# A change to a kernel

A Trainium2 kernel in raw Bass for eight cores. Each change is traced through the code before it is run; then its result is given, and at the end why.

## The inputs

From the reference program:

~~~python
kernel_name = 'mk_sandwich_d1_jaxref_1024_3c224f'
def setup_inputs(seed: int = 0):
    np.random.seed(seed)
    _w = jnp.asarray
    def _L0_attn_setup():
        import jax, jax.numpy as jnp
        import numpy as np
        D_MODEL = 1024
        NUM_HEADS = 16
        D_K = D_MODEL // NUM_HEADS
        key = jax.random.key(seed)
        ks = jax.random.split(key, 9)
        s = 1.0 / np.sqrt(D_MODEL)
        x = jax.random.normal(ks[0], (2, 2048, D_MODEL), dtype=jnp.float32)
        Wq = jax.random.uniform(ks[1], (D_MODEL, D_MODEL), jnp.float32, -s, s)
        bq = jax.random.uniform(ks[2], (D_MODEL,), jnp.float32, -s, s)
        Wk = jax.random.uniform(ks[3], (D_MODEL, D_MODEL), jnp.float32, -s, s)
        bk = jax.random.uniform(ks[4], (D_MODEL,), jnp.float32, -s, s)
        Wv = jax.random.uniform(ks[5], (D_MODEL, D_MODEL), jnp.float32, -s, s)
        bv = jax.random.uniform(ks[6], (D_MODEL,), jnp.float32, -s, s)
        Wo = jax.random.uniform(ks[7], (D_MODEL, D_MODEL), jnp.float32, -s, s)
        bo = jax.random.uniform(ks[8], (D_MODEL,), jnp.float32, -s, s)
        return {'x': x, 'Wq': Wq, 'bq': bq, 'Wk': Wk, 'bk': bk, 'Wv': Wv, 'bv': bv, 'Wo': Wo, 'bo': bo}
    _L0_attn_in = _L0_attn_setup()
    def _L0_ffn_setup():
        import jax, jax.numpy as jnp
        import numpy as np
        DIM = 1024
        HIDDEN = 3072
        SCALE = 1.0 / 127.0
        def _dequant(w_int, dtype):
            return w_int.astype(dtype) * jnp.asarray(SCALE, dtype)
        key = jax.random.key(seed)
        k_x, k_g, k_u, k_d = jax.random.split(key, 4)
        x = jax.random.normal(k_x, (4, 2048, DIM), dtype=jnp.float32)
        w_gate = jax.random.randint(k_g, (HIDDEN, DIM), -127, 128, dtype=jnp.int32)
        w_up = jax.random.randint(k_u, (HIDDEN, DIM), -127, 128, dtype=jnp.int32)
        w_down = jax.random.randint(k_d, (DIM, HIDDEN), -127, 128, dtype=jnp.int32)
        return {'x': x, 'w_gate': w_gate, 'w_up': w_up, 'w_down': w_down}
    _L0_ffn_in = _L0_ffn_setup()
    _d = {
        "L0_attn_x": _L0_attn_in["x"],
        "L0_attn_Wq": _L0_attn_in["Wq"],
        "L0_attn_bq": _L0_attn_in["bq"],
        "L0_attn_Wk": _L0_attn_in["Wk"],
        "L0_attn_bk": _L0_attn_in["bk"],
        "L0_attn_Wv": _L0_attn_in["Wv"],
        "L0_attn_bv": _L0_attn_in["bv"],
        "L0_attn_Wo": _L0_attn_in["Wo"],
        "L0_attn_bo": _L0_attn_in["bo"],
        "L0_ffn_w_gate": _L0_ffn_in["w_gate"],
        "L0_ffn_w_up": _L0_ffn_in["w_up"],
        "L0_ffn_w_down": _L0_ffn_in["w_down"],
    }
    _x0 = _d["L0_attn_x"]
    _d["L0_attn_x"] = jax.random.normal(jax.random.fold_in(jax.random.key(seed), 1), (32, 2048, 1024), dtype=_x0.dtype)
    del _x0
    return _d
~~~

## The kernel

This version passes the check below. Parts that the changes do not touch are left out, as marked.

~~~python
import contextlib
import numpy as np
import concourse.bass as bass
import concourse.mybir as mybir
from concourse.bass_utils import run_bass_kernel_spmd
F32 = mybir.dt.float32
BF16 = mybir.dt.bfloat16
I32 = mybir.dt.int32
AF = mybir.ActivationFunctionType
ALU = mybir.AluOpType
D = 1024
S = 2048
NSEQ = 4
FF = 3072
EPS = 1e-5
QSC = 1.0 / 127.0
NPAIR = 8
NHC = FF // 128
RING = 5
NST = 6
VW = 132
OW = 66
KVW = 2048 + 512 + 16 * VW
NGAP = 128
class Plan:
    def __init__(self, nseq):
        self.nblk = 4 * nseq
        self.items = []
        self.bank = {}
        self.bank_was = {}
        self.bank_now = {}
        self.lnb = {}
        self.lnb_was = {}
        self.lnb_now = {}
        self.of = {}
        self.of_was = {}
        self.of_now = {}
        self.st = {}
        self.st_was = {}
        self.st_now = {}
        self.ring_key = []
        self.ring_no = {}
        self.ring_was = {}
        self.ring_slot = {}
        self.stores_at = {}
        self.res_at = {}
        self.cast_step = {}
        self.nk = 0
        self.nv = 0
        self.kno = {}
        self.vno = {}
    def add(self, *item):
        self.items.append(item)
        return item
    def take_bank(self, item, b):
        self.bank[item] = b
        self.bank_was[item] = self.bank_now.get(b)
        self.bank_now[b] = item
    def take_st(self, item):
        k = len(self.st) % NST
        self.st[item] = k
        self.st_was[item] = self.st_now.get(k)
        self.st_now[k] = item
def resident(kind, blk):
    return kind in "kvq" and blk <= 4
def make_plan(nseq):
    p = Plan(nseq)
    nblk = p.nblk
    npairs = nblk * NPAIR
    fill = {"banks": [6, 7, 4, 5, 0, 1, 2, 3], "i": 0}
    open_bank = [None]
    def next_bank():
        b = fill["banks"][fill["i"] % len(fill["banks"])]
        fill["i"] += 1
        return next_bank() if b == open_bank[0] else b
    tasks = []
    def pump(n):
        for _ in range(n):
            if not tasks:
                return
            task = tasks.pop(0)
            if next(task["gen"], None) is None:
                task["done"] = True
            else:
                tasks.insert(min(1, len(tasks)), task)
    def start_task(gen):
        task = {"gen": gen, "done": False}
        tasks.append(task)
        return task
    def advance(task):
        made = next(task["gen"], None)
        if made is None:
            task["done"] = True
            tasks.remove(task)
        return made != 0
    def ensure(task):
        while not task["done"]:
            assert advance(task), "a task waits for a tile that is still held"
    units_left = {}
    ring = {"loaded": 0, "free": [(sl, None) for sl in range(RING)], "uses": [0] * RING}
    def load_units():
        while ring["loaded"] < len(p.ring_key) and ring["free"]:
            n = ring["loaded"]
            sl, p.ring_was[n] = ring["free"].pop(0)
            ring["uses"][sl] += 1
            p.ring_slot[n] = (sl, ring["uses"][sl])
            p.add("ring", n)
            ring["loaded"] += 1
    last_res = [None]
    def unit_done(key, item):
        if resident(key[0], key[1]):
            last_res[0] = item
            return
        assert p.ring_no[key] < ring["loaded"], "a unit is used before it is loaded"
        units_left[key] -= 1
        if units_left[key] == 0:
            ring["free"].append((p.ring_slot[p.ring_no[key]][0], item))
            load_units()
    lnb_held = [False] * 3
    lnb_sets = {1: [0, 1, 2], 3: [1, 2]}
    def lnb_free(which):
        free = [sl for sl in lnb_sets[which] if not lnb_held[sl]]
        return free[0] if free else None
    def lnb_take(item, sl):
        lnb_held[sl] = True
        p.lnb[item] = sl
        p.lnb_was[item] = p.lnb_now.get(sl)
    def lnb_give(sl, item):
        lnb_held[sl] = False
        p.lnb_now[sl] = item
    def xin_load(n):
        if n < 4 * nblk:
            p.add("xin", n)
    ln1_tasks = {}
    def ln1_task(blk, t4):
        n = 4 * blk + t4
        if t4 >= 2:
            ensure(ln1_tasks[blk][t4 - 2])
        p.take_st(p.add("ln1a", n))
        yield 1
        while lnb_free(1) is None or (t4 > 0 and not ln1_tasks[blk][t4 - 1]["done"]):
            yield 0
        lnb_take(("ln1b", n), lnb_free(1))
        p.add("ln1b", n)
        xin_load(n + 2)
    def ln1_start(blk):
        for t4 in range(4):
            ln1_tasks[blk][t4] = start_task(ln1_task(blk, t4))
    def tr1(blk, t4):
        def go():
            ensure(ln1_tasks[blk][t4])
            item = ("tr1", 4 * blk + t4)
            p.take_bank(item, next_bank())
            p.add(*item)
            lnb_give(p.lnb[("ln1b", 4 * blk + t4)], item)
        return go, ()
    def kq(kind, blk, oc):
        key = (kind, blk, oc // 2)
        def go():
            item = (kind, blk, oc)
            p.take_bank(item, next_bank())
            unit_done(key, item)
            p.kno[item] = p.nk
            p.nk += 1
            p.add(*item)
        return go, (key,)
    def v(blk, n, t4):
        keys = (("v", blk, 2 * n), ("v", blk, 2 * n + 1))
        def go():
            item = ("v", blk, n, t4)
            p.take_bank(item, next_bank())
            for key in keys:
                unit_done(key, item)
            p.vno[item] = p.nv
            p.nv += 1
            p.add(*item)
        return go, keys
    of_task = [None] * 3
    of_busy = [False] * 3
    of_n = [0]
    def of_take(who):
        sl = of_n[0] % 3
        of_n[0] += 1
        while of_busy[sl]:
            assert advance(of_task[sl]), "a norm cannot go on"
        of_busy[sl] = True
        p.of[who] = sl
        p.of_was[who] = p.of_now.get(sl)
    def of_give(who):
        of_busy[p.of[who]] = False
        p.of_now[p.of[who]] = who
    lno_tasks = {}
    def xr_load(n):
        if n < 4 * nblk:
            p.add("xr", n)
# ... lines 196 to 212 left out
    def o(blk, t4, n):
        keys = (("o", blk, 2 * n), ("o", blk, 2 * n + 1))
        def go():
            item = ("o", blk, t4, n)
            p.take_bank(item, next_bank())
            for key in keys:
                unit_done(key, item)
            who = ("o", 4 * blk + t4)
            if n == 0:
                of_take(who)
            p.add(*item)
            if n == 1:
                lno_tasks[4 * blk + t4] = start_task(lno_task(blk, t4))
                of_task[p.of[who]] = lno_tasks[4 * blk + t4]
        return go, keys
    def tr3(blk, t4):
        def go():
            n = 4 * blk + t4
            ensure(lno_tasks[n])
            p.take_bank(("tr3", n), next_bank())
            p.add("tr3", n)
            lnb_give(p.lnb[("lno4", n)], ("tr3", n))
        return go, ()
    def gu(blk, hc, which):
        key = ("g", blk, hc)
        def go():
            item = ("gu"[which], blk, hc)
            p.take_bank(item, next_bank())
            unit_done(key, item)
            p.add(*item)
        return go, (key,)
    fin_tasks = {}
    def fin_task(blk, t4):
        n = 4 * blk + t4
        p.take_st(p.add("fin1", n))
        yield 1
        p.add("fin2", n)
        of_give(("f", n))
        yield 1
        p.add("fin3", n)
# ... lines 253 to 255 left out
        def piece(n, third):
            def go():
                if third == 0:
                    state["b"] = next_bank()
                    p.take_bank(("d", n4, n), state["b"])
                    if n == 0:
                        if t4 >= 2:
                            ensure(fin_tasks[n4 - 2])
                        of_take(("f", n4))
                        p.add("xf", n4)
                open_bank[0] = state["b"] if third < 2 else None
                p.add("d", n4, n, third)
                if third == 2 and n == 1:
                    fin_tasks[n4] = start_task(fin_task(blk, t4))
                    of_task[p.of[("f", n4)]] = fin_tasks[n4]
            return go, ()
        return [piece(n, third) for n in range(2) for third in range(3)]
    def kv_load(P):
        if P < npairs:
            p.stores_at[P] = (p.nk, p.nv)
            p.add("kv", P)
    def tr_a(P):
        p.take_bank(("trA", P), next_bank())
        p.add("trA", P)
    def qk_step(i):
        p.add("qk", i)
    def pv_step(i):
        P = i // 8
        p.add("pv", i)
        if i % 8 == 7:
            kv_load(P + 2)
            p.add("epi", P)
    def t1_list(blk):
        ln1_tasks[blk] = [None] * 4
        return [tr1(blk, t4) for t4 in range(4)]
    def spread(into, extra, lo, hi):
        out = list(into)
        for k in reversed(range(len(extra))):
            out.insert(lo + (k + 1) * (hi - lo) // len(extra), extra[k])
        return out
    def k_list(blk):
        return [kq("k", blk, oc) for oc in range(8)]
    def q_list(blk):
        return [kq("q", blk, oc) for oc in range(8)]
    def v_list(blk):
        return [v(blk, n, t4) for n in range(2) for t4 in range(4)]
    def kv_list(blk):
        return [c for pair in zip(k_list(blk), v_list(blk)) for c in pair]
    pro = t1_list(0) + kv_list(0)
    for blk in range(1, 4):
        pro = spread(pro, t1_list(blk), len(pro) - 8, len(pro))
        if blk == 1:
            pro += q_list(0)
        pro += kv_list(blk)
    pro_end = q_list(1)
    phases = []
    for b in range(nblk):
        place = {}
        def lay(chunks, g0, g1):
            for k, c in enumerate(chunks):
                place.setdefault(g0 + k * (g1 - g0) // len(chunks), []).append(c)
        if b == 0:
            lay(t1_list(4), 2, 10)
            lay(k_list(4) + q_list(4) + v_list(4), 10, 80)
            lay(q_list(2) + q_list(3), 80, NGAP - 4)
        else:
            gus = [gu(b - 1, hc, which) for hc in range(NHC) for which in range(2)]
            ol = [[o(b - 1, t, n) for n in range(2)] for t in range(4)]
# ... lines 324 to 341 left out
                g = lay_at[24 + 2 * t] if b >= 2 else free[16 + 2 * t]
                place.setdefault(g, []).append(t3[t])
        if 5 <= b + 5 < nblk:
            lay(t1_list(b + 5), 104, NGAP)
        phases.append(place)
    last = nblk - 1
    post = []
# ... lines 349 to 355 left out
        for _, keys in chunks:
# ... lines 357 to 361 left out
                    p.ring_no[key] = len(p.ring_key)
                    p.ring_key.append(key)
                units_left[key] += 1
    xin_load(0)
    xin_load(1)
    for u in range(4):
        p.add("res", "k", u)
    ln1_start(0)
    for t4 in range(2):
        ensure(ln1_tasks[0][t4])
    p.add("vobias")
    for u in range(4):
        p.add("res", "v", u)
    for t4 in range(2):
        pro.pop(0)[0]()
        ensure(ln1_tasks[0][t4 + 2])
    for u in range(4):
        p.add("res", "q", u)
    for n, c in enumerate(pro):
        if n in (2, 30, 50):
            ln1_start(1 + (2, 30, 50).index(n))
        c[0]()
        pump(1)
    kv_load(0)
    kv_load(1)
    lnb_sets[1] = [0]
    if nblk > 4:
        ln1_start(4)
    for c in pro_end:
        c[0]()
        pump(1)
    parks = [("park", k, u) for k in "kvq" for u in range(4)]
    late_casts = ([("cast", "o", u) for u in range(4)] + [("cast", "g", u) for u in range(NHC)]
                  + [("castd", u) for u in range(12)])
    fill["banks"] = [6, 7]
    p.attn_was = [p.bank_now.get(b) for b in range(6)]
    late_tr = []
    qk_step(0)
    for b in range(nblk):
        for ss in range(64):
# ... lines 402 to 404 left out
            for part in range(2):
# ... lines 406 to 411 left out
                    load_units()
                    xr_load(0)
                    xr_load(1)
                if late_casts and (gap % 6 == 0 if b else gap < 4 or gap % 6 == 0):
                    item = late_casts.pop(0)
                    p.res_at[item] = last_res[0]
                    p.cast_step[item] = i
                    p.add(*item)
                if parks and gap % 8 == 6:
                    p.add(*parks.pop(0))
                if gap % 16 == 2 and i >= 8:
                    late_tr.append(i // 8 - 1)
# ... lines 424 to 438 left out
COUNTS = {
# ... lines 440 to 447 left out
def tally(items):
    now = {}
    at = {}
    for item in items:
        counts = COUNTS.get(item[0], {})
        if item[0] == "d" and item[3] == 2:
            counts = {"fill": 1, "aev": 1}
        for name, n in counts.items():
            now[name] = now.get(name, 0) + n
            at[(name, item)] = now[name]
    return at
class Waits:
    def __init__(self, e):
        self.e = e
        self.seen = {}
    def wait_ge(self, sem, value):
        if self.seen.get(sem.name, 0) < value:
            self.e.wait_ge(sem, value)
            self.seen[sem.name] = value
def build_program(nseq=NSEQ):
    nblk = 4 * nseq
    plan = make_plan(nseq)
    items = plan.items
    at = tally(items)
    nc = bass.Bass("TRN2", target_bir_lowering=False)
    dram = lambda n, shp, d, kind="Internal": nc.dram_tensor(n, shp, d, kind=kind).ap()
    X = dram("x", [nseq * S, D], F32, "ExternalInput")
    OUT = dram("out", [nseq * S, D], F32, "ExternalOutput")
    WSRC = {k: dram("w" + k, [4, 128, 2048], F32, "ExternalInput") for k in "kqvo"}
    WGU = dram("wgu", [NHC, 128, 2048], I32, "ExternalInput")
    WDN = dram("wdn", [128, NHC * D], I32, "ExternalInput")
    BKT = dram("bkt", [128, 8], F32, "ExternalInput")
    BQT = dram("bqt", [128, 8], F32, "ExternalInput")
    BV = dram("bv", [1, D], F32, "ExternalInput")
    BO = dram("bo", [1, D], F32, "ExternalInput")
    WBF = {k: dram("w" + k + "_bf", [4, 128, 2048], BF16) for k in "kqvo"}
    WBF["g"] = dram("wgu_bf", [NHC, 128, 2048], BF16)
    KD = dram("k_d", [nseq * NPAIR, 128, S], BF16)
    VD = dram("v_d", [nseq * NPAIR, 128, 16 * VW], BF16)
    QD = dram("q_d", [nblk * NPAIR, 128, 512], BF16)
    X1D = dram("x1_d", [nseq * S, D], F32)
    es = contextlib.ExitStack()
    sb = lambda n, shp, d: es.enter_context(nc.sbuf_tensor(n, shp, d)).ap()
    sem = lambda n: es.enter_context(nc.semaphore(n))
# ... lines 492 to 499 left out
    ln3_t = sb("ln3_t", [128, 8 * 512], BF16)
    kv_t = sb("kv_t", [128, 2 * KVW], BF16)
    xin = sb("xin", [128, 2 * D], F32)
    lnb = sb("lnb", [128, 3 * D], BF16)
    xr = sb("xr", [128, 2 * D], F32)
    xf = sb("xf", [128, 2 * D], F32)
    of_t = sb("of_t", [128, 3 * D], F32)
    kst = sb("kst", [128, 2 * 512], BF16)
    vst = sb("vst", [128, 2 * 4 * VW], BF16)
# ... lines 509 to 511 left out
    bkt = sb("bkt_s", [128, 8], F32)
    bqt = sb("bqt_s", [128, 8], F32)
# ... lines 514 to 521 left out
    ps = es.enter_context(nc.psum_tensor("ps", [128, 4096], F32)).ap()
    ps_bf = ps.bitcast(BF16)
    bank = lambda b: ps[:, 512 * b:512 * (b + 1)]
    s_iota = sem("iota_made")
    s_const = sem("constants_made")
    s_bk = sem("bk_loaded")
    s_bq = sem("bq_loaded")
    s_bv = sem("bv_loaded")
    s_bo = sem("bo_loaded")
    s_res = {(k, u): sem("res_%s%d" % (k, u)) for k in "kvq" for u in range(4)}
    s_cast = {(k, u): sem("cast_%s%d" % (k, u)) for k in "kvqo" for u in range(4)}
    s_cast.update({("g", u): sem("cast_g%d" % u) for u in range(NHC)})
    s_wd = [sem("wd_loaded%d" % u) for u in range(12)]
    s_ring = [sem("ring_loaded%d" % i) for i in range(RING)]
    s_xin = [sem("x_loaded%d" % i) for i in range(2)]
    s_xr = [sem("xr_loaded%d" % i) for i in range(2)]
    s_xf = [sem("xf_loaded%d" % i) for i in range(2)]
    s_kst = [sem("kq_stored%d" % i) for i in range(2)]
    s_vst = [sem("v_stored%d" % i) for i in range(2)]
    s_x1s = [sem("x1_stored%d" % i) for i in range(2)]
    s_out = [sem("out_stored%d" % i) for i in range(2)]
    s_kv = [sem("kv_loaded%d" % i) for i in range(2)]
    s_fill = sem("product_made")
# ... lines 545 to 553 left out
    s_ap = sem("norm_applied")
# ... lines 555 to 558 left out
    def wait_bank(w, item):
        was = plan.bank_was[item]
        if was is None:
            return
        if was[0] == "scores":
            w.wait_ge(s_exp, 128 * nblk - 1 + was[1])
        elif was[0] in dve_kinds:
            w.wait_ge(s_dev, at[("dev", was)])
        else:
            w.wait_ge(s_aev, at[("aev", was + (2,) if was[0] == "d" else was)])
    def wait_of(w, who):
        was = plan.of_was[who]
        if was is None:
            return
        if was[0] == "o":
            w.wait_ge(s_x1, at[("x1", ("lno2", was[1]))])
        else:
            w.wait_ge(s_fin, at[("fin", ("fin2", was[1]))])
    def wait_st(w, item):
        was = plan.st_was[item]
        if was is None:
            return
        if was[0] == "ln1a":
            w.wait_ge(s_ap, at[("ap", ("ln1b", was[1]))])
        elif was[0] == "lno1":
            w.wait_ge(s_pool, at[("pool", was)])
        elif was[0] == "lno3":
            w.wait_ge(s_ap, at[("ap", ("lno4", was[1]))])
        else:
            w.wait_ge(s_fin, at[("fin", ("fin3", was[1]))])
    def wait_unit(w, key):
        kind, blk, u = key
        if resident(kind, blk):
            w.wait_ge(s_res[(kind, u)], 16)
        else:
            sl, use = plan.ring_slot[plan.ring_no[key]]
            w.wait_ge(s_ring[sl], 16 * use)
    res_col = {"k": 0, "v": 4 * 2048, "q": 8 * 2048}
    def unit_ap(key):
        kind, blk, u = key
        if resident(kind, blk):
            c0 = res_col[kind] + u * 2048
            return wd_t[:, c0:c0 + 2048]
        s0 = plan.ring_slot[plan.ring_no[key]][0] * 2048
        return ring[:, s0:s0 + 2048]
    def ln1_fm(blk):
        if 1 <= blk <= 3:
            return h_t[:, (blk - 1) * 4096:blk * 4096]
        return ln1_t
    def of_ap(who):
        sl = plan.of[who]
        return of_t[:, sl * D:(sl + 1) * D]
    stat = lambda item: mv[:, 2 * plan.st[item]:2 * plan.st[item] + 2]
    mean_of = lambda item: mv[:, 2 * plan.st[item]:2 * plan.st[item] + 1]
    var_of = lambda item: mv[:, 2 * plan.st[item] + 1:2 * plan.st[item] + 2]
    ve_of = lambda item: rs[:, 2 * plan.st[item]:2 * plan.st[item] + 1]
    rstd_of = lambda item: rs[:, 2 * plan.st[item] + 1:2 * plan.st[item] + 2]
    half = lambda t, n: t[:, (n % 2) * D:(n % 2 + 1) * D]
    def sync_program(e):
        w = Waits(e)
        e.dma_start(out=bkt, in_=BKT).then_inc(s_bk, 16)
        e.dma_start(out=bqt, in_=BQT).then_inc(s_bq, 16)
        for item in items:
            kind = item[0]
            if kind == "xin":
                n = item[1]
                if n >= 2:
                    w.wait_ge(s_ap, at[("ap", ("ln1b", n - 2))])
                e.dma_start(out=half(xin, n), in_=X[128 * n:128 * n + 128, :]).then_inc(
                    s_xin[n % 2], 16)
            elif kind == "park":
                _, k, u = item
                c0 = res_col[k] + u * 2048
# ... lines 632 to 634 left out
            elif kind == "ring":
                n = item[1]
                k, _, u = plan.ring_key[n]
                if plan.ring_was[n] is not None:
                    w.wait_ge(s_fill, at[("fill", plan.ring_was[n])])
                w.wait_ge(s_cast[(k, u)], 16)
                sl = plan.ring_slot[n][0]
                e.dma_start(out=ring[:, sl * 2048:(sl + 1) * 2048], in_=WBF[k][u]).then_inc(
                    s_ring[sl], 16)
            elif kind in ("k", "q"):
                _, blk, oc = item
                sl = plan.kno[item] % 2
                if kind == "k":
                    g = blk % 4
                    dst = KD[(blk // 4) * NPAIR + oc][:, g * 512:(g + 1) * 512]
                else:
                    dst = QD[blk * NPAIR + oc]
                w.wait_ge(s_aev, at[("aev", item)])
                e.dma_start(out=dst, in_=kst[:, sl * 512:(sl + 1) * 512]).then_inc(
                    s_kst[sl], 16)
            elif kind == "v":
                _, blk, n, t4 = item
                sl = plan.vno[item] % 2
                kt = 4 * (blk % 4) + t4
                p0 = (blk // 4) * NPAIR + 4 * n
                dst = VD[p0:p0 + 4, :, kt * VW:(kt + 1) * VW].rearrange("j p c -> p j c")
                w.wait_ge(s_dev, at[("dev", item)])
                e.dma_start(out=dst, in_=vst[:, sl * 4 * VW:(sl + 1) * 4 * VW].rearrange(
                    "p (j c) -> p j c", c=VW)).then_inc(s_vst[sl], 16)
            elif kind == "kv":
                P = item[1]
# ... lines 666 to 668 left out
                src = (blk // 4) * NPAIR + pr
                if P >= 2:
                    w.wait_ge(s_pv, 16 * (P - 1))
                nk, nv = plan.stores_at[P]
                for j in range(2):
                    w.wait_ge(s_kst[j], 16 * ((nk + 1 - j) // 2))
                    w.wait_ge(s_vst[j], 16 * ((nv + 1 - j) // 2))
                e.dma_start(out=kv_t[:, base:base + 2048], in_=KD[src]).then_inc(s_kv[sl], 16)
                e.dma_start(out=kv_t[:, base + 2048:base + 2560],
                            in_=QD[P]).then_inc(s_kv[sl], 16)
                e.dma_start(out=kv_t[:, base + 2560:base + KVW],
                            in_=VD[src]).then_inc(s_kv[sl], 16)
            elif kind == "xr":
                n = item[1]
                if n >= 2:
                    w.wait_ge(s_x1s[n % 2], 16 * (n // 2))
                    w.wait_ge(s_ap, at[("ap", ("lno4", n - 2))])
                e.dma_start(out=half(xr, n), in_=X[128 * n:128 * n + 128, :]).then_inc(
                    s_xr[n % 2], 16)
            elif kind == "lno2":
                n = item[1]
                w.wait_ge(s_x1, at[("x1", item)])
                e.dma_start(out=X1D[128 * n:128 * n + 128, :], in_=half(xr, n)).then_inc(
                    s_x1s[n % 2], 16)
            elif kind == "xf":
                n = item[1]
                if n >= 2:
                    w.wait_ge(s_out[n % 2], 16 * (n // 2))
                w.wait_ge(s_x1s[n % 2], 16 * (n // 2 + 1))
                e.dma_start(out=half(xf, n), in_=X1D[128 * n:128 * n + 128, :]).then_inc(
                    s_xf[n % 2], 16)
            elif kind == "fin3":
                n = item[1]
                w.wait_ge(s_fin, at[("fin", item)])
                e.dma_start(out=OUT[128 * n:128 * n + 128, :], in_=half(xf, n)).then_inc(
                    s_out[n % 2], 16)
        for j in range(2):
            w.wait_ge(s_out[j], 16 * 2 * nblk)
    def tensor_program(e):
        w = Waits(e)
        def transposes(item, slot):
            b = plan.bank[item]
            for c in range(8):
                t = e.transpose(ps_bf[:, 1024 * b + 128 * c:1024 * b + 128 * (c + 1)],
                                lnb[:, slot * D + 128 * c:slot * D + 128 * (c + 1)], ident)
            t.then_inc(s_fill, 1)
        for item in items:
# ... lines 716 to 791 left out
            elif kind == "qk":
                i = item[1]
                P = i // 8
# ... lines 795 to 813 left out
            elif kind == "pv":
                i = item[1]
                P = i // 8
# ... lines 817 to 838 left out
            elif kind == "trA":
                P = item[1]
# ... lines 841 to 848 left out
    def scalar_program(e):
        w = Waits(e)
        for item in items:
            kind = item[0]
            if kind == "tr1":
# ... lines 854 to 859 left out
                elif blk > 4:
                    w.wait_ge(s_fill, at[("fill", ("q", blk - 1, 7))])
                    w.wait_ge(s_fill, at[("fill", ("v", blk - 1, 1, 3))])
                e.activation(
                    ln1_fm(blk).rearrange("p (c t) -> p c t", t=512)[:, :, 128 * t4:128 * t4 + 128],
                    ps_bf[:, 1024 * b:1024 * (b + 1)].rearrange("p (c t) -> p c t", t=128),
                    AF.Copy).then_inc(s_aev, 1)
            elif kind in ("k", "q"):
                oc = item[2]
                m = plan.kno[item]
                sl = m % 2
                w.wait_ge(s_fill, at[("fill", item)])
                w.wait_ge(s_bk, 16)
                w.wait_ge(s_bq, 16)
                if m >= 2:
                    w.wait_ge(s_kst[sl], 16 * (m // 2))
                e.activation(kst[:, sl * 512:(sl + 1) * 512], bank(plan.bank[item]), AF.Identity,
                             bias=(bkt if kind == "k" else bqt)[:, oc:oc + 1]).then_inc(s_aev, 1)
            elif kind == "g":
                _, blk, hc = item
                sl = hc % 2
                w.wait_ge(s_fill, at[("fill", item)])
                was = ("u", blk, hc - 2) if hc >= 2 else ("u", blk - 1, NHC - 2 + hc)
                if ("dev", was) in at:
# ... lines 884 to 902 left out
    def vector_program(e):
        w = Waits(e)
        def statistics(item, src):
            k = plan.st[item]
            wait_st(w, item)
            e.bn_stats(bst[:, 12 * k:12 * k + 6], src[:, 0:512])
            e.bn_stats(bst[:, 12 * k + 6:12 * k + 12], src[:, 512:1024]).then_inc(s_bn, 1)
            w.wait_ge(s_bn, at[("bn", item)] - 1)
            e.bn_aggr(stat(item), bst[:, 12 * k:12 * k + 12].rearrange(
                "p (g x) -> p g x", x=6)).then_inc(s_bn, 1)
        w.wait_ge(s_iota, 2)
        e.tensor_tensor(ident, iot_p, iot_c, ALU.is_equal).then_inc(s_const, 1)
        e.memset(nhalf, -0.5).then_inc(s_const, 1)
        e.memset(vst, 1.0).then_inc(s_const, 1)
        for item in items:
            kind = item[0]
            if kind == "ln1a":
                n = item[1]
                w.wait_ge(s_xin[n % 2], 16 * (n // 2 + 1))
                statistics(item, half(xin, n))
            elif kind == "ln1b":
                n = item[1]
                sl = plan.lnb[item]
                st = ("ln1a", n)
                w.wait_ge(s_pool, at[("pool", st)])
                if plan.lnb_was[item] is not None:
                    w.wait_ge(s_fill, at[("fill", plan.lnb_was[item])])
                e.tensor_scalar(lnb[:, sl * D:(sl + 1) * D], half(xin, n), mean_of(st),
                                rstd_of(st), ALU.subtract, ALU.mult).then_inc(s_ap, 1)
            elif kind == "v":
                n = item[2]
                m = plan.vno[item]
                sl = m % 2
                w.wait_ge(s_fill, at[("fill", item)])
                w.wait_ge(s_bv, 16)
                w.wait_ge(s_const, 3)
                if m >= 2:
                    w.wait_ge(s_vst[sl], 16 * (m // 2))
                heads = lambda a: a.rearrange("p (x c) -> p x c", c=64)
                dst = vst[:, sl * 4 * VW:(sl + 1) * 4 * VW].rearrange(
                    "p (x c) -> p x c", c=OW)[:, :, 0:64]
                e.tensor_tensor(dst, heads(bank(plan.bank[item])),
                                heads(bvb[:, n * 512:(n + 1) * 512]), ALU.add).then_inc(s_dev, 1)
            elif kind == "o":
                _, blk, t4, n = item
                who = ("o", 4 * blk + t4)
                w.wait_ge(s_fill, at[("fill", item)])
                w.wait_ge(s_bo, 16)
                wait_of(w, who)
# ... lines 952 to 977 left out
            elif kind == "tr3":
                n = item[1]
                blk, t4 = n // 4, n % 4
                b = plan.bank[item]
                w.wait_ge(s_fill, at[("fill", item)])
                if blk > 0:
                    w.wait_ge(s_fill, at[("fill", ("u", blk - 1, NHC - 1))])
                e.tensor_copy(
                    ln3_t.rearrange("p (c t) -> p c t", t=512)[:, :, 128 * t4:128 * t4 + 128],
                    ps_bf[:, 1024 * b:1024 * (b + 1)].rearrange(
                        "p (c t) -> p c t", t=128)).then_inc(s_dev, 1)
# ... lines 989 to 1007 left out
            elif kind == "epi":
                P = item[1]
# ... lines 1010 to 1022 left out
            elif kind == "trA":
                P = item[1]
# ... lines 1025 to 1048 left out
    def gpsimd_program(e):
        w = Waits(e)
        def rstd(item, scale, first):
            w.wait_ge(s_bn, at[("bn", item)])
            w.wait_ge(s_const, 2)
            e.tensor_scalar(ve_of(item), var_of(item), scale, EPS, ALU.mult,
                            ALU.add).then_inc(s_pool, 1)
            w.wait_ge(s_pool, first)
            e.tensor_tensor(rstd_of(item), ve_of(item), nhalf, ALU.pow).then_inc(s_pool, 1)
        e.iota(iot_p, [[0, 128]], channel_multiplier=1,
               allow_small_or_imprecise_dtypes=True).then_inc(s_iota, 1)
        e.iota(iot_c, [[1, 128]], channel_multiplier=0,
               allow_small_or_imprecise_dtypes=True).then_inc(s_iota, 1)
        for item in items:
            kind = item[0]
            if kind == "res":
                _, k, u = item
                c0 = res_col[k] + u * 2048
                e.dma_start(out=wd_t[:, c0:c0 + 2048], in_=WSRC[k][u]).then_inc(s_res[(k, u)], 16)
            elif kind == "vobias":
                e.dma_start(out=bvb, in_=BV.broadcast_to([128, D])).then_inc(s_bv, 16)
                e.dma_start(out=bob, in_=BO.broadcast_to([128, D])).then_inc(s_bo, 16)
            elif kind == "cast":
                _, k, u = item
                src = WGU[u] if k == "g" else WSRC[k][u]
                if plan.cast_step[item] > 0:
                    w.wait_ge(s_exp, 2 * plan.cast_step[item])
                e.dma_start(out=WBF[k][u], in_=src).then_inc(s_cast[(k, u)], 16)
            elif kind == "castd":
                u = item[1]
                w.wait_ge(s_exp, 2 * plan.cast_step[item])
                w.wait_ge(s_fill, at[("fill", plan.res_at[item])])
                for k in "kvq":
                    for i in range(4):
# ... lines 1083 to 1118 left out
    def col_units(w):
        return c(f(w).reshape(8, 128, 4, 2, 128).transpose(2, 1, 3, 0, 4).reshape(4, 128, 2048))
    def row_units(w):
        return c(f(w).reshape(2, 4, 128, 2, 512).transpose(3, 0, 2, 1, 4).reshape(4, 128, 2048))
# ... lines 1123 to 1130 left out
        bkt=c(f(bk).reshape(8, 128).T), bqt=c(f(bq).reshape(8, 128).T),
# ... lines 1132 to 1139 left out
_NC_CACHE = None
def kernel(L0_attn_x, L0_attn_Wq, L0_attn_bq, L0_attn_Wk, L0_attn_bk,
# ... lines 1142 to 1144 left out
    if _NC_CACHE is None:
        _NC_CACHE = build_program()
# ... lines 1147 to 1150 left out
    res = run_bass_kernel_spmd(nc, in_maps, core_ids=list(range(8)))
# ... lines 1152 to 1154 left out
~~~

## The check

Each version is built for the chip and then run in the instruction-level simulator with its race detector on. The run must end, and the outputs must be finite and agree with the reference within bounds. A version can fail by a data race, a semaphore race, a deadlock, NaN or inf, wrong values, a read of memory that it has not written, or a refusal by the build. The simulator fills memory that was never written with NaN and refuses most reads of bytes that still belong to an earlier tile.

## Change 1, to the kernel above

~~~diff
--- before.py
+++ after.py
@@ -22,6 +22,9 @@
 OW = 66
 KVW = 2048 + 512 + 16 * VW
 NGAP = 128
+NEK = 8
+NEV = 7
+NX4 = 20
 class Plan:
     def __init__(self, nseq):
         self.nblk = 4 * nseq
@@ -45,10 +48,13 @@
         self.stores_at = {}
         self.res_at = {}
         self.cast_step = {}
-        self.nk = 0
-        self.nv = 0
-        self.kno = {}
-        self.vno = {}
+        self.cast_after = {}
+        self.kslot = {}
+        self.vslot = {}
+        self.kuses = [0] * (2 + NEK)
+        self.vuses = [0] * (2 + NEV)
+        self.nk = [0, 0]
+        self.nv = [0, 0]
     def add(self, *item):
         self.items.append(item)
         return item
@@ -56,6 +62,18 @@
         self.bank[item] = b
         self.bank_was[item] = self.bank_now.get(b)
         self.bank_now[b] = item
+    def take_kst(self, item):
+        early = resident(item[0], item[1])
+        k = 2 + self.nk[1] % NEK if early else self.nk[0] % 2
+        self.nk[early] += 1
+        self.kuses[k] += 1
+        self.kslot[item] = (k, self.kuses[k])
+    def take_vst(self, item):
+        early = resident(item[0], item[1])
+        k = 2 + self.nv[1] % NEV if early else self.nv[0] % 2
+        self.nv[early] += 1
+        self.vuses[k] += 1
+        self.vslot[item] = (k, self.vuses[k])
     def take_st(self, item):
         k = len(self.st) % NST
         self.st[item] = k
@@ -63,6 +81,17 @@
         self.st_now[k] = item
 def resident(kind, blk):
     return kind in "kvq" and blk <= 4
+def xin_slot(n):
+    if n < NX4:
+        return n % 4, n // 4 + 1, n - 4 if n >= 4 else None
+    use = NX4 // 4 + (n - NX4) // 2 + 1
+    return n % 2, use, n - 2 if n >= NX4 + 2 else n - 4
+def xin_next(n):
+    if n < NX4 - 4:
+        return n + 4
+    if n < NX4 - 2:
+        return n + 4
+    return n + 2 if n >= NX4 else None
 def make_plan(nseq):
     p = Plan(nseq)
     nblk = p.nblk
@@ -129,7 +158,7 @@
         lnb_held[sl] = False
         p.lnb_now[sl] = item
     def xin_load(n):
-        if n < 4 * nblk:
+        if n is not None and n < 4 * nblk:
             p.add("xin", n)
     ln1_tasks = {}
     def ln1_task(blk, t4):
@@ -142,7 +171,19 @@
             yield 0
         lnb_take(("ln1b", n), lnb_free(1))
         p.add("ln1b", n)
-        xin_load(n + 2)
+        xin_load(xin_next(n))
+    def ln1a_early(blk, t4):
+        def go():
+            p.take_st(p.add("ln1a", 4 * blk + t4))
+        return go, ()
+    def ln1b_early(blk, t4):
+        def go():
+            n = 4 * blk + t4
+            lnb_take(("ln1b", n), lnb_free(1))
+            p.add("ln1b", n)
+            xin_load(xin_next(n))
+            ln1_tasks[blk][t4] = {"done": True}
+        return go, ()
     def ln1_start(blk):
         for t4 in range(4):
             ln1_tasks[blk][t4] = start_task(ln1_task(blk, t4))
@@ -160,8 +201,7 @@
             item = (kind, blk, oc)
             p.take_bank(item, next_bank())
             unit_done(key, item)
-            p.kno[item] = p.nk
-            p.nk += 1
+            p.take_kst(item)
             p.add(*item)
         return go, (key,)
     def v(blk, n, t4):
@@ -171,8 +211,7 @@
             p.take_bank(item, next_bank())
             for key in keys:
                 unit_done(key, item)
-            p.vno[item] = p.nv
-            p.nv += 1
+            p.take_vst(item)
             p.add(*item)
         return go, keys
     of_task = [None] * 3
@@ -272,7 +311,7 @@
         return [piece(n, third) for n in range(2) for third in range(3)]
     def kv_load(P):
         if P < npairs:
-            p.stores_at[P] = (p.nk, p.nv)
+            p.stores_at[P] = (tuple(p.kuses), tuple(p.vuses))
             p.add("kv", P)
     def tr_a(P):
         p.take_bank(("trA", P), next_bank())
@@ -301,12 +340,11 @@
         return [v(blk, n, t4) for n in range(2) for t4 in range(4)]
     def kv_list(blk):
         return [c for pair in zip(k_list(blk), v_list(blk)) for c in pair]
-    pro = t1_list(0) + kv_list(0)
+    pro = t1_list(0) + k_list(0) + v_list(0)
     for blk in range(1, 4):
         pro = spread(pro, t1_list(blk), len(pro) - 8, len(pro))
-        if blk == 1:
-            pro += q_list(0)
         pro += kv_list(blk)
+    pro += q_list(0)
     pro_end = q_list(1)
     phases = []
     for b in range(nblk):
@@ -315,9 +353,13 @@
             for k, c in enumerate(chunks):
                 place.setdefault(g0 + k * (g1 - g0) // len(chunks), []).append(c)
         if b == 0:
-            lay(t1_list(4), 2, 10)
-            lay(k_list(4) + q_list(4) + v_list(4), 10, 80)
-            lay(q_list(2) + q_list(3), 80, NGAP - 4)
+            t1 = t1_list(4)
+            lay(q_list(2) + q_list(3), 3, 45)
+            for t in range(4):
+                place.setdefault(19 + 6 * t, []).append(ln1a_early(4, t))
+                place.setdefault(21 + 6 * t, []).append(ln1b_early(4, t))
+                place.setdefault(24 + 6 * t, []).append(t1[t])
+            lay(k_list(4) + q_list(4) + v_list(4), 46, 112)
         else:
             gus = [gu(b - 1, hc, which) for hc in range(NHC) for which in range(2)]
             ol = [[o(b - 1, t, n) for n in range(2)] for t in range(4)]
@@ -342,7 +384,7 @@
                 g = lay_at[24 + 2 * t] if b >= 2 else free[16 + 2 * t]
                 place.setdefault(g, []).append(t3[t])
         if 5 <= b + 5 < nblk:
-            lay(t1_list(b + 5), 104, NGAP)
+            lay(t1_list(b + 5), 104 if b else 112, NGAP)
         phases.append(place)
     last = nblk - 1
     post = []
@@ -362,37 +404,51 @@
                     p.ring_no[key] = len(p.ring_key)
                     p.ring_key.append(key)
                 units_left[key] += 1
-    xin_load(0)
-    xin_load(1)
-    for u in range(4):
-        p.add("res", "k", u)
-    ln1_start(0)
-    for t4 in range(2):
-        ensure(ln1_tasks[0][t4])
+    parks = [("park", k, u) for k in "kvq" for u in range(4)]
+    late_casts = ([("cast", "o", u) for u in range(4)] + [("cast", "g", u) for u in range(NHC)]
+                  + [("castd", u) for u in range(12)])
+    for n in range(4):
+        xin_load(n)
+    first = [(ln1a_early(0, t), ln1b_early(0, t)) for t in range(4)]
+    first[0][0][0]()
+    first[1][0][0]()
+    p.add("res", "k", 0)
+    first[0][1][0]()
+    first[2][0][0]()
+    p.add("res", "k", 1)
+    first[1][1][0]()
+    first[3][0][0]()
+    p.add("res", "k", 2)
+    p.add("res", "k", 3)
+    first[2][1][0]()
     p.add("vobias")
     for u in range(4):
         p.add("res", "v", u)
-    for t4 in range(2):
-        pro.pop(0)[0]()
-        ensure(ln1_tasks[0][t4 + 2])
-    for u in range(4):
-        p.add("res", "q", u)
+    pro.pop(0)[0]()
+    first[3][1][0]()
+    chunk = 0
     for n, c in enumerate(pro):
-        if n in (2, 30, 50):
-            ln1_start(1 + (2, 30, 50).index(n))
+        if n in (3, 24, 44):
+            ln1_start(1 + (3, 24, 44).index(n))
         c[0]()
         pump(1)
+        if c[1]:
+            chunk += 1
+            if chunk in (17, 19, 21, 23):
+                p.res_at[("res", "q", (chunk - 17) // 2)] = last_res[0]
+                p.add("res", "q", (chunk - 17) // 2)
+            if chunk > 24 and chunk % 6 == 0:
+                item = late_casts.pop(0)
+                p.cast_after[item] = last_res[0]
+                p.add(*item)
+            if 24 < chunk <= 72 and chunk % 6 == 3:
+                p.add(*parks.pop(0))
     kv_load(0)
     kv_load(1)
     lnb_sets[1] = [0]
-    if nblk > 4:
-        ln1_start(4)
     for c in pro_end:
         c[0]()
         pump(1)
-    parks = [("park", k, u) for k in "kvq" for u in range(4)]
-    late_casts = ([("cast", "o", u) for u in range(4)] + [("cast", "g", u) for u in range(NHC)]
-                  + [("castd", u) for u in range(12)])
     fill["banks"] = [6, 7]
     p.attn_was = [p.bank_now.get(b) for b in range(6)]
     late_tr = []
@@ -412,12 +468,12 @@
                     load_units()
                     xr_load(0)
                     xr_load(1)
-                if late_casts and (gap % 6 == 0 if b else gap < 4 or gap % 6 == 0):
+                if late_casts and (128 * b + gap) % 7 == 0:
                     item = late_casts.pop(0)
                     p.res_at[item] = last_res[0]
                     p.cast_step[item] = i
                     p.add(*item)
-                if parks and gap % 8 == 6:
+                if parks and gap % 12 == 5:
                     p.add(*parks.pop(0))
                 if gap % 16 == 2 and i >= 8:
                     late_tr.append(i // 8 - 1)
@@ -533,11 +589,11 @@
     s_cast.update({("g", u): sem("cast_g%d" % u) for u in range(NHC)})
     s_wd = [sem("wd_loaded%d" % u) for u in range(12)]
     s_ring = [sem("ring_loaded%d" % i) for i in range(RING)]
-    s_xin = [sem("x_loaded%d" % i) for i in range(2)]
+    s_xin = [sem("x_loaded%d" % i) for i in range(4)]
     s_xr = [sem("xr_loaded%d" % i) for i in range(2)]
     s_xf = [sem("xf_loaded%d" % i) for i in range(2)]
-    s_kst = [sem("kq_stored%d" % i) for i in range(2)]
-    s_vst = [sem("v_stored%d" % i) for i in range(2)]
+    s_kst = [sem("kq_stored%d" % i) for i in range(2 + NEK)]
+    s_vst = [sem("v_stored%d" % i) for i in range(2 + NEV)]
     s_x1s = [sem("x1_stored%d" % i) for i in range(2)]
     s_out = [sem("out_stored%d" % i) for i in range(2)]
     s_kv = [sem("kv_loaded%d" % i) for i in range(2)]
@@ -614,18 +670,35 @@
     ve_of = lambda item: rs[:, 2 * plan.st[item]:2 * plan.st[item] + 1]
     rstd_of = lambda item: rs[:, 2 * plan.st[item] + 1:2 * plan.st[item] + 2]
     half = lambda t, n: t[:, (n % 2) * D:(n % 2 + 1) * D]
+    xf_bf = xf.bitcast(BF16)
+    def xin_ap(n):
+        return half(xin if xin_slot(n)[0] < 2 else xr, n)
+    def kst_ap(sl):
+        if sl < 2:
+            return kst[:, sl * 512:(sl + 1) * 512]
+        return ln3_t[:, (sl - 2) * 512:(sl - 1) * 512]
+    def vst_ap(sl):
+        if sl < 2:
+            return vst[:, sl * 4 * VW:(sl + 1) * 4 * VW]
+        return xf_bf[:, (sl - 2) * 4 * VW:(sl - 1) * 4 * VW]
+    early_k = [sum(resident(k, blk) for k, blk, oc in plan.kslot if plan.kslot[(k, blk, oc)][0] == j)
+               for j in range(2 + NEK)]
+    early_v = [sum(sl == j for sl, use in plan.vslot.values()) if j >= 2 else 0
+               for j in range(2 + NEV)]
     def sync_program(e):
         w = Waits(e)
-        e.dma_start(out=bkt, in_=BKT).then_inc(s_bk, 16)
-        e.dma_start(out=bqt, in_=BQT).then_inc(s_bq, 16)
         for item in items:
             kind = item[0]
             if kind == "xin":
                 n = item[1]
-                if n >= 2:
-                    w.wait_ge(s_ap, at[("ap", ("ln1b", n - 2))])
-                e.dma_start(out=half(xin, n), in_=X[128 * n:128 * n + 128, :]).then_inc(
-                    s_xin[n % 2], 16)
+                sl, _, was = xin_slot(n)
+                if was is not None:
+                    w.wait_ge(s_ap, at[("ap", ("ln1b", was))])
+                e.dma_start(out=xin_ap(n), in_=X[128 * n:128 * n + 128, :]).then_inc(
+                    s_xin[sl], 16)
+                if n == 3:
+                    e.dma_start(out=bkt, in_=BKT).then_inc(s_bk, 16)
+                    e.dma_start(out=bqt, in_=BQT).then_inc(s_bq, 16)
             elif kind == "park":
                 _, k, u = item
                 c0 = res_col[k] + u * 2048
@@ -643,23 +716,23 @@
                     s_ring[sl], 16)
             elif kind in ("k", "q"):
                 _, blk, oc = item
-                sl = plan.kno[item] % 2
+                sl = plan.kslot[item][0]
                 if kind == "k":
                     g = blk % 4
                     dst = KD[(blk // 4) * NPAIR + oc][:, g * 512:(g + 1) * 512]
                 else:
                     dst = QD[blk * NPAIR + oc]
                 w.wait_ge(s_aev, at[("aev", item)])
-                e.dma_start(out=dst, in_=kst[:, sl * 512:(sl + 1) * 512]).then_inc(
+                e.dma_start(out=dst, in_=kst_ap(sl)).then_inc(
                     s_kst[sl], 16)
             elif kind == "v":
                 _, blk, n, t4 = item
-                sl = plan.vno[item] % 2
+                sl = plan.vslot[item][0]
                 kt = 4 * (blk % 4) + t4
                 p0 = (blk // 4) * NPAIR + 4 * n
                 dst = VD[p0:p0 + 4, :, kt * VW:(kt + 1) * VW].rearrange("j p c -> p j c")
                 w.wait_ge(s_dev, at[("dev", item)])
-                e.dma_start(out=dst, in_=vst[:, sl * 4 * VW:(sl + 1) * 4 * VW].rearrange(
+                e.dma_start(out=dst, in_=vst_ap(sl).rearrange(
                     "p (j c) -> p j c", c=VW)).then_inc(s_vst[sl], 16)
             elif kind == "kv":
                 P = item[1]
@@ -669,10 +742,11 @@
                 src = (blk // 4) * NPAIR + pr
                 if P >= 2:
                     w.wait_ge(s_pv, 16 * (P - 1))
-                nk, nv = plan.stores_at[P]
-                for j in range(2):
-                    w.wait_ge(s_kst[j], 16 * ((nk + 1 - j) // 2))
-                    w.wait_ge(s_vst[j], 16 * ((nv + 1 - j) // 2))
+                kuses, vuses = plan.stores_at[P]
+                for j in range(2 + NEK):
+                    w.wait_ge(s_kst[j], 16 * kuses[j])
+                for j in range(2 + NEV):
+                    w.wait_ge(s_vst[j], 16 * vuses[j])
                 e.dma_start(out=kv_t[:, base:base + 2048], in_=KD[src]).then_inc(s_kv[sl], 16)
                 e.dma_start(out=kv_t[:, base + 2048:base + 2560],
                             in_=QD[P]).then_inc(s_kv[sl], 16)
@@ -683,6 +757,8 @@
                 if n >= 2:
                     w.wait_ge(s_x1s[n % 2], 16 * (n // 2))
                     w.wait_ge(s_ap, at[("ap", ("lno4", n - 2))])
+                else:
+                    w.wait_ge(s_ap, at[("ap", ("ln1b", NX4 - 2 + n))])
                 e.dma_start(out=half(xr, n), in_=X[128 * n:128 * n + 128, :]).then_inc(
                     s_xr[n % 2], 16)
             elif kind == "lno2":
@@ -694,6 +770,9 @@
                 n = item[1]
                 if n >= 2:
                     w.wait_ge(s_out[n % 2], 16 * (n // 2))
+                else:
+                    for j in range(2, 2 + NEV):
+                        w.wait_ge(s_vst[j], 16 * early_v[j])
                 w.wait_ge(s_x1s[n % 2], 16 * (n // 2 + 1))
                 e.dma_start(out=half(xf, n), in_=X1D[128 * n:128 * n + 128, :]).then_inc(
                     s_xf[n % 2], 16)
@@ -866,14 +945,13 @@
                     AF.Copy).then_inc(s_aev, 1)
             elif kind in ("k", "q"):
                 oc = item[2]
-                m = plan.kno[item]
-                sl = m % 2
+                sl, use = plan.kslot[item]
                 w.wait_ge(s_fill, at[("fill", item)])
                 w.wait_ge(s_bk, 16)
                 w.wait_ge(s_bq, 16)
-                if m >= 2:
-                    w.wait_ge(s_kst[sl], 16 * (m // 2))
-                e.activation(kst[:, sl * 512:(sl + 1) * 512], bank(plan.bank[item]), AF.Identity,
+                if use > 1:
+                    w.wait_ge(s_kst[sl], 16 * (use - 1))
+                e.activation(kst_ap(sl), bank(plan.bank[item]), AF.Identity,
                              bias=(bkt if kind == "k" else bqt)[:, oc:oc + 1]).then_inc(s_aev, 1)
             elif kind == "g":
                 _, blk, hc = item
@@ -914,12 +992,14 @@
         e.tensor_tensor(ident, iot_p, iot_c, ALU.is_equal).then_inc(s_const, 1)
         e.memset(nhalf, -0.5).then_inc(s_const, 1)
         e.memset(vst, 1.0).then_inc(s_const, 1)
+        e.memset(xf_bf[:, 0:NEV * 4 * VW], 1.0).then_inc(s_const, 1)
         for item in items:
             kind = item[0]
             if kind == "ln1a":
                 n = item[1]
-                w.wait_ge(s_xin[n % 2], 16 * (n // 2 + 1))
-                statistics(item, half(xin, n))
+                sl, use, _ = xin_slot(n)
+                w.wait_ge(s_xin[sl], 16 * use)
+                statistics(item, xin_ap(n))
             elif kind == "ln1b":
                 n = item[1]
                 sl = plan.lnb[item]
@@ -927,19 +1007,18 @@
                 w.wait_ge(s_pool, at[("pool", st)])
                 if plan.lnb_was[item] is not None:
                     w.wait_ge(s_fill, at[("fill", plan.lnb_was[item])])
-                e.tensor_scalar(lnb[:, sl * D:(sl + 1) * D], half(xin, n), mean_of(st),
+                e.tensor_scalar(lnb[:, sl * D:(sl + 1) * D], xin_ap(n), mean_of(st),
                                 rstd_of(st), ALU.subtract, ALU.mult).then_inc(s_ap, 1)
             elif kind == "v":
                 n = item[2]
-                m = plan.vno[item]
-                sl = m % 2
+                sl, use = plan.vslot[item]
                 w.wait_ge(s_fill, at[("fill", item)])
                 w.wait_ge(s_bv, 16)
-                w.wait_ge(s_const, 3)
-                if m >= 2:
-                    w.wait_ge(s_vst[sl], 16 * (m // 2))
+                w.wait_ge(s_const, 4)
+                if use > 1:
+                    w.wait_ge(s_vst[sl], 16 * (use - 1))
                 heads = lambda a: a.rearrange("p (x c) -> p x c", c=64)
-                dst = vst[:, sl * 4 * VW:(sl + 1) * 4 * VW].rearrange(
+                dst = vst_ap(sl).rearrange(
                     "p (x c) -> p x c", c=OW)[:, :, 0:64]
                 e.tensor_tensor(dst, heads(bank(plan.bank[item])),
                                 heads(bvb[:, n * 512:(n + 1) * 512]), ALU.add).then_inc(s_dev, 1)
@@ -982,6 +1061,9 @@
                 w.wait_ge(s_fill, at[("fill", item)])
                 if blk > 0:
                     w.wait_ge(s_fill, at[("fill", ("u", blk - 1, NHC - 1))])
+                else:
+                    for j in range(2, 2 + NEK):
+                        w.wait_ge(s_kst[j], 16 * early_k[j])
                 e.tensor_copy(
                     ln3_t.rearrange("p (c t) -> p c t", t=512)[:, :, 128 * t4:128 * t4 + 128],
                     ps_bf[:, 1024 * b:1024 * (b + 1)].rearrange(
@@ -1064,6 +1146,8 @@
             if kind == "res":
                 _, k, u = item
                 c0 = res_col[k] + u * 2048
+                if item in plan.res_at:
+                    w.wait_ge(s_fill, at[("fill", plan.res_at[item])])
                 e.dma_start(out=wd_t[:, c0:c0 + 2048], in_=WSRC[k][u]).then_inc(s_res[(k, u)], 16)
             elif kind == "vobias":
                 e.dma_start(out=bvb, in_=BV.broadcast_to([128, D])).then_inc(s_bv, 16)
@@ -1071,7 +1155,9 @@
             elif kind == "cast":
                 _, k, u = item
                 src = WGU[u] if k == "g" else WSRC[k][u]
-                if plan.cast_step[item] > 0:
+                if item in plan.cast_after:
+                    w.wait_ge(s_fill, at[("fill", plan.cast_after[item])])
+                elif plan.cast_step[item] > 0:
                     w.wait_ge(s_exp, 2 * plan.cast_step[item])
                 e.dma_start(out=WBF[k][u], in_=src).then_inc(s_cast[(k, u)], 16)
             elif kind == "castd":
~~~

### Trace

1. The hunks, in order.
   - Constants NEK=8, NEV=7, NX4=20.
   - Plan: `kslot`, `vslot`, `kuses`, `vuses` replace `kno`/`vno`; `take_kst` and `take_vst` send resident items (blk <= 4) to slots 2 and up.
   - `xin_slot`/`xin_next`: four x slots for n < 20, two after.
   - `ln1a_early`/`ln1b_early`; `stores_at` holds tuples.
   - Prologue order: k(0), v(0), then q(0) last; phase 0 re-laid; tr1(5) from gap 112.
   - `res q` moves later in the prologue, 8 casts and 8 parks move into it; late casts go every 7 gaps.
   - Semaphores: 4 `s_xin`, 10 `s_kst`, 9 `s_vst`.
   - Aliases: x slots 2, 3 in `xr`; k/q stages in `ln3_t`; v stages in `xf` as bf16.
   - New waits in xr, xf, tr3, res and cast; a third constant memset; bkt/bqt loads after xin 3.

2. x slots. n=0..3 use slots 0..3, use 1. n=16 is slot 0 use 5; n=20 gives `20//4 + 0 + 1` = 6 on slot 0, was 16; n=21 is slot 1 use 6, was 17; n=22 is slot 0 use 7, was 20. `xin_next`: 0→4, 15→19, 16→20, 17→21, 18 and 19→None, 20→22. Each n is loaded once, after the ln1b that frees its slot. `xin_ap(18)` is half 0 of `xr`, slot 2; 19 is half 1. Each reload waits `s_ap` of `was`, so a slot's semaphore has one load in flight. Addresses, uses and waits agree.

3. Does the real xr load overwrite x rows still being read? xr(0) waits ln1b 18 and xr(1) waits ln1b 19, the last readers of those halves. Later xr loads keep their old waits. No race there. Whether xr(0) stands in the list after ln1b 18 (gap 33 of block 0) turns on the left-out condition above `load_units()`. Were it before about gap 15, sync would stop ahead of kv(2). The printed lines do not show the gap, so this stays open and no fault is claimed.

4. Prologue norms. ln1b 0, 1, 2 take lnb slots 0, 1, 2; `pro.pop(0)[0]()` runs tr1(0,0), which gives slot 0; ln1b 3 takes it. `ensure` on `{"done": True}` returns at once. tr1(0,1..3) run at n=0..2, and `ln1_start(1)` at n=3 finds all three slots free.
   After the pop, tr1(1,·) sits at n=13, 16, 19, 22 and block 2 starts at 24; tr1(2,·) at 33, 36, 39, 42 and block 3 starts at 44. No norm task of a block starts while the previous block still holds slots. The planning asserts are not reached.

5. Block 4 norms. `lnb_sets[1]` is [0]. ln1a at 19+6t, ln1b at 21+6t, tr1 at 24+6t: slot 0 is taken at 21, given at 24, taken again at 27, so `lnb_free(1)` is never None, provided block 5's norms start later. That start is in left-out lines; tr1(5) is laid from 112. The k, q, v chunks of block 4 occupy 46 to 46+23*66//24 = 109. So tr1(5), which waits for q(4,7) and v(4,1,3), follows both; the move from 104 to 112 is what keeps it from waiting on a later product.

6. Could tr1(4) overwrite `ln1_t` under q(0), now later? The scalar wait for block 4 is left out, but the copy must wait for its own transposes' `s_fill`. q(0) is issued on TensorE before tr1(4), and the Trainium skill's TensorE page states that matmuls start and complete in program order. q(0) is therefore done. q(2), q(3) read `h_t` earlier than before.

7. k/q stages. NEK*512 = 4096 columns, exactly `ln3_t`. 40 k and 40 q resident items give 10 uses per slot. Scalar waits `s_kst[sl]` at 16*(use-1) before rewriting; sync stores after `s_aev`. The next owner of `ln3_t` is tr3: block 0 waits `s_kst[j] >= 16*early_k[j]` = 160 on all eight. For j = 0, 1 no resident entry exists and they are not looped. Those stores precede tr3 in the list, so the wait can be met, and the DMA completion also covers scalar's writes.

8. v stages. 7*528 = 3696 of the 4096 bf16 columns of `xf`. Column 64 of each head must be 1.0 and column 65 must be written: `e.memset(xf_bf[:, 0:NEV * 4 * VW], 1.0)` writes both, and v waits `s_const` 4. No store reads bytes that an xf load replaces, and none reads unwritten bytes.

9. kv loads. `kuses` counts stores already placed when kv is added, since `take_kst` comes just before `p.add`. Sync issues them earlier, so `16 * kuses[j]` is exact. Every increment of 16 on one slot is separated by the next use's wait. K, V of blocks 0..3 and q(0) are all before kv(0); q(1) is in `pro_end`, before kv(8).

10. gpsimd. `res q` waits the fill of the chunk just added, e.g. ("k",1,0) at chunk 17; the norms it needs are earlier in gpsimd's own list. First use of q weights is q(0), after all four loads. A prologue cast has `cast_after`; the rest have `cast_step`, so neither lookup misses. Chunks 30, 36, ..., 72 take 8 casts (o0-3, g0-3). Block 0 at gaps 0, 7, ..., 126 takes 19, g4 to g22; g23 is at block 1 gap 5, where it was at gap 12. No g cast comes later than before, so the ring's `s_cast` waits are not pushed back in the list.

11. castd overwrites the resident weights. It runs at block 1 gaps 12 to 89; `res_at` is then ("v",4,1,3), the last resident reader at gap 109 of block 0. The 12 parks end at gap 41 of block 0: 8 in the prologue (chunks 27 to 69, k and v only), q at 5, 17, 29, 41, after `res q`. The park's own wait is in lines 632-634, left out.

12. Build matters. SBUF tensors do not grow. Semaphores grow by 17; the named ones sum to about 120, below the 256 that the Trainium skill's overview gives. The memset is SBUF bf16 on VectorE; the other operands change address only. The bkt/bqt loads keep their `s_bk`, `s_bq` waits. The removed `ln1_start(4)` is replaced by the early pair, and `t1_list(4)` creates the list those fill.

13. Weighing. No printed line leaves a conflict. The riskiest new access is the staging in `xf` and `ln3_t`, closed by the `s_vst` and `s_kst` waits at xf 0, 1 and tr3 of block 0. The remaining doubt is the left-out gap of the first xr load against ln1b 18 and 19, which would show as a deadlock. The forecast is a pass.

Verdict before the run: it passes the check (chance of passing: 77 in 100).

### Result

The version passed the check. It also gave the right result on a Trainium2 chip.

## Why change 1 passed

A near version deadlocked:

~~~text
DeadlockException: Deadlock detected!
simulate(): machine quiescent with 5 timeline(s) still parked — deadlock:
  Core 0: ACT waits for PE, PE waits for ACT.
  Core 0: ACT is stuck at I-49641 (EventSemaphore, just before kernel.py:942): product_made (Sem208) is 141 and must be >= 151. PE I-5861 (Matmult, kernel.py:827) would add 1, but comes 14 instructions after I-5847, where PE is stuck; 1522 more instructions would add to it.
[cut]
~~~

From that version to this one:

~~~diff
--- before.py
+++ after.py
@@ -355,10 +355,10 @@
         if b == 0:
             t1 = t1_list(4)
-            lay(q_list(2) + q_list(3), 3, 51)
+            lay(q_list(2) + q_list(3), 3, 45)
             for t in range(4):
-                place.setdefault(24 + 6 * t, []).append(ln1a_early(4, t))
-                place.setdefault(26 + 6 * t, []).append(ln1b_early(4, t))
-                place.setdefault(29 + 6 * t, []).append(t1[t])
-            lay(k_list(4) + q_list(4) + v_list(4), 54, NGAP - 2)
+                place.setdefault(19 + 6 * t, []).append(ln1a_early(4, t))
+                place.setdefault(21 + 6 * t, []).append(ln1b_early(4, t))
+                place.setdefault(24 + 6 * t, []).append(t1[t])
+            lay(k_list(4) + q_list(4) + v_list(4), 46, 112)
         else:
             gus = [gu(b - 1, hc, which) for hc in range(NHC) for which in range(2)]
@@ -385,5 +385,5 @@
                 place.setdefault(g, []).append(t3[t])
         if 5 <= b + 5 < nblk:
-            lay(t1_list(b + 5), 104, NGAP)
+            lay(t1_list(b + 5), 104 if b else 112, NGAP)
         phases.append(place)
     last = nblk - 1
~~~

The place that broke most easily is the first tr1 of block 5. On ACT it runs `w.wait_ge(s_fill, at[("fill", ("v", blk - 1, 1, 3))])`, because it overwrites an input that block 4's products still read. That product must therefore come earlier in the item list.

In this version `lay(k_list(4) + q_list(4) + v_list(4), 46, 112)` puts the last chunk at 46 + 23*66//24 = gap 109. `lay(t1_list(b + 5), 104 if b else 112, NGAP)` then puts tr1(5) at 112, 116, 120 and 124.

The near version laid those chunks over 54 to 126, so v(4,1,3) stood at gap 123, while tr1(5) began at 104. Counting one fill each for trA and tr1 (the counts table is left out, so this is inferred), v(4,1,3) brings `product_made` to 96 + 16 + 4 + 24 + 4 + 7 = 151, and the v chunk at gap 105 brings it to 141. Those are the message's two values. ACT stood in tr1(5) before its copy. PE then waited for ACT, likely for exponentials queued behind that copy; the message does not name the pair. The rule comes from the code: each engine follows the item order.

The trace in hindsight. The forecast was right. Step 5 decided it: it put block 4's last chunk at gap 109 and said the move from 104 to 112 "is what keeps it from waiting on a later product", which is the near version's fault.



Step 13 named the staging in `xf` and `ln3_t` as the riskiest access; the near run instead broke in tr1(5).

The pass settles for the simulator step 3's doubt about the first xr load, and step 5's about the start of block 5's norms. Steps 3, 5, 6 and 11 rested partly on left-out lines.

To carry over. When a statically ordered kernel moves chunks between schedule positions, compute the last position of each chunk that another engine's item waits for, and check that it precedes that item in the list.
